# A change to a kernel

A Trainium2 kernel in raw Bass. Each change is traced through the code before it is run; then its result is given, and at the end why.

## The inputs

From the reference program:

~~~python
kernel_name = 'mk_conv_attn_hybrid_d2_conv_nchw128_r2_171883'
~~~

The reference program's inputs, by name, type and shape:

~~~text
x: float32 [4, 64, 32, 32]
L0_conv_wq: float32 [32, 64]
L0_conv_wk: float32 [32, 64]
L0_conv_wv: float32 [32, 64]
L0_conv_wo: float32 [64, 32]
L1_attn_Wq: float32 [64, 512]
L1_attn_Wk: float32 [64, 512]
L1_attn_Wv: float32 [64, 512]
L1_attn_Wo: float32 [512, 64]
L1_ffn_W: float32 [64, 64]
L1_ffn_V: float32 [64, 64]
L1_ffn_gamma: float32 [64]
L1_ffn_beta: float32 [64]
~~~

## The kernel

This version passes the check below. Parts that the changes do not touch are left out, as marked.

~~~python
import concourse.bass as bass
from concourse import mybir
from contextlib import ExitStack
B, C, N = 4, 64, 1024
MC = 32
H, D = 8, 64
P = 128
NT = N // P
CW = 512
NC = N // CW
TPC = CW // P
UNITS = B * H
# ... lines 13 to 18 stand in the diff
RESIDUAL_LIMIT = 2.0 ** -21
K_IDENT, K_AVG, K_MASK_T, K_MASK_R, K_DIFF = 0, 128, 256, 384, 512
CONST_COLS = 640
NEG = -1e30
class Sems:
    def __init__(self, sem, tag):
# ... lines 25 to 29 left out
        self.values = sem(f"{tag}_values_accumulated")
# ... lines 31 to 33 left out
        self.added = sem(f"{tag}_chunk_added")
        self.prep = sem(f"{tag}_prep_in_psum")
# ... lines 36 to 39 left out
class Phase:
    def __init__(self, causal, prep, dve_items):
        self.causal = causal
# ... lines 43 to 48 left out
        self.last = [max(i for i, it in enumerate(self.items) if it[0] == c) for c in range(NC)]
        self.first = [min(i for i, it in enumerate(self.items) if it[0] == c) for c in range(NC)]
        self.maxes = []
        for t in range(NT):
            keys = (t + 1) * P if causal else N
# ... lines 54 to 57 left out
        self.prep = prep
        self.nprep = prep + len(self.maxes) + 1
# ... lines 60 to 67 left out
def build(nc, x_cm, x_tm, conv_w, conv_proj, w_q, w_k, w_v, w_o, ffn, gb, const, out):
    f32, f16, bf16, i32 = mybir.dt.float32, mybir.dt.float16, mybir.dt.bfloat16, mybir.dt.int32
    ALU, ACT, AX = mybir.AluOpType, mybir.ActivationFunctionType, mybir.AxisListType.X
    ds = bass.ds
    CONV = Phase(causal=False, prep=6, dve_items={1, 4, 7, 10, 13})
    ATTN = Phase(causal=True, prep=2, dve_items={2, 6, 10})
    SCALE = float(D) ** -0.5
    ctx = ExitStack()
    with ctx:
        def sb(name, shape, dt=f32):
            return ctx.enter_context(nc.sbuf_tensor(name, shape, dt))
        def sem(name):
            return ctx.enter_context(nc.semaphore(name))
        xc = sb("x_channels", [C, B * N])
        tok = sb("tokens", [P, NT * B * C])
        cw = sb("conv_weights", [C, 3 * P])
        cproj = sb("conv_projection", [P, PO])
        wq = sb("w_q", [C, H * D])
        wk = sb("w_k", [C, H * D])
        wv = sb("w_v", [C, H * D])
        wo = sb("w_o", [P, H // 2, C])
        ffn_w = sb("ffn_weights", [P, 2, P])
        gbt = sb("gamma_beta", [P, 2])
        cst = sb("constants", [P, CONST_COLS])
# ... lines 92 to 94 left out
        wqT = sb("wq_pairs_T", [P, H // 2, P])
        wkT = sb("wk_pairs_T", [P, H // 2, P])
        wvT = sb("wv_pairs_T", [P, H // 2, P])
        a_hi = sb("qk_matrix_high", [P, H * P], f16)
        a_lo = sb("qk_matrix_low", [P, H * P], f16)
        proj = sb("attn_projection", [P, H * PO])
        cxs = sb("conv_keys", [P, B * N], f16)
        cxt = sb("conv_values", [P, B * NT * P], f16)
        xs = sb("attn_keys", [P, B * N], f16)
        xt = sb("attn_values", [P, B * NT * P], f16)
# ... lines 105 to 109 left out
        zs = sb("z", [P, NC, CW])
        rden = sb("reciprocal_denominators", [P, NC, TPC])
        cmx = [sb(f"conv_partial_max{i}", [P, NT, NC]) for i in range(2)]
        amx = [sb(f"attn_partial_max{i}", [P, NT, NC]) for i in range(2)]
# ... lines 114 to 122 stand in the diff
        t2T = sb("tokens_channels", [P, 2 * N])
        wx = sb("wx", [P, 2 * N])
        wx16 = sb("wx_fp16", [P, 2 * N], f16)
        v16 = sb("v_fp16", [P, P], f16)
        y16 = [sb(f"y_fp16_{i}", [P, 2, N + 1], f16) for i in range(2)]
        y32 = [sb(f"y_{i}", [P, 2, N + 1]) for i in range(2)]
        zsw = sb("pre_activation", [P, 4, CW])
        bst = sb("bn_stats", [P, 4, 6])
# ... lines 131 to 134 left out
        flag = sb("not_solved", [1, 2], i32)
        zseq = sb("seq_pre_activation", [P, 2])
        diff = zsw[:].rearrange("p k c -> p (k c)")
        outt = xh3T
# ... lines 139 to 145 stand in the diff
        s_cst = sem("constants_loaded")
        s_ffn = sem("ffn_loaded")
        s_init = sem("dve_constants_ready")
        s_pinit = sem("pool_constants_ready")
        s_wt = sem("transposed_weights_in_psum")
        s_wtc = sem("transposed_weights_copied")
        s_am = sem("qk_and_projection_matrices_in_psum")
        s_ahi = sem("qk_matrix_high_ready")
        s_amd = sem("attn_matrices_ready")
        s_chain = sem("dve_chain")
# ... lines 156 to 161 stand in the diff
        s_trd = sem("residual_transposes_copied")
        s_wxp = sem("wx_in_psum")
        s_bn1 = sem("bn_means_local")
        s_bn2 = sem("bn_mean_in_psum")
        s_bn3 = sem("bn_var_local")
        s_bn4 = sem("bn_var_in_psum")
        s_bn5 = sem("bn_affine_ready")
# ... lines 169 to 183 left out
        def by_head(t, r):
            return t[:].rearrange("p (g r c) -> p g r c", r=2, c=P)[:, :, r, :]
        def link(ins):
            CHAIN[0] += 1
            ins.then_inc(s_chain, 1)
            nc.vector.wait_ge(s_chain, CHAIN[0])
# ... lines 190 to 195 left out
        def pe_queries(ph, s, u, par, b, h, k):
# ... lines 197 to 200 left out
            nc.tensor.matmul(o[:], a_lo[:, ds(h * P, P)], r, start=False, stop=True).then_inc(s.prep, 1)
# ... lines 202 to 227 left out
        def pe_max_transpose(ph, s, u, par):
# ... lines 229 to 231 left out
            nc.tensor.transpose(pe_bank(ph, par, k)[0:NT, 0:P], m8[par][:], cst[:, K_IDENT:K_IDENT + P]) \
                .then_inc(s.prep, 1)
        def pe_scores(ph, s, u, par, keys, b, n, first_unit):
# ... lines 235 to 238 left out
            if n == 0:
                nc.tensor.wait_ge(s.maxrow, 16 * (u + 1))
                nc.tensor.wait_ge(s.prep_used, (u + 1) * ph.nprep)
# ... lines 242 to 245 left out
            ins = nc.tensor.matmul(o[:, off:CW], lhs, q_lo[par][:, lo:hi], start=False, stop=not diag)
            if diag:
                ins = nc.tensor.matmul(o[:, off:off + P], identbf[:], masks[:, 0, :], start=False, stop=True)
            ins.then_inc(s.scores, 1)
# ... lines 250 to 253 left out
        def pe_values(ph, s, u, values, b, n, first_unit):
            c, j, off, _ = ph.items[n]
            if n == ph.first[c] and not first_unit:
                nc.tensor.wait_ge(s.zcopied, u * NC + c - 1)
# ... lines 258 to 263 left out
            nc.tensor.matmul(ZT[c][:, off:CW], lhs, p_lo[:, q, off:CW], start=False,
                             stop=(n == ph.last[c])).then_inc(s.values, 1)
        def pe_project(ph, s, u, pr, c, first_unit):
            nc.tensor.wait_ge(s.zcopied, u * NC + c + 1)
            if not (first_unit and c == 0):
                nc.tensor.wait_ge(s.added, u * NC + c)
            for t in range(TPC):
                last = nc.tensor.matmul(PJ[:, t * PO:(t + 1) * PO], zs[:, c, t * P:(t + 1) * P], pr,
                                        start=True, stop=True)
            last.then_inc(s.projected, 1)
        def value_slots(ph):
# ... lines 275 to 291 stand in the diff
                    if prev is not None and n == proj_slot(ph, c) - ph.n:
                        pe_project(ph, s, u - 1, prev[2], c, prev[3])
        def pe_drain(ph, s, u, values, b, pr):
            for n in range(ph.n, ph.n + LAG):
                pe_values(ph, s, u, values, b, n - LAG, False)
            pe_project(ph, s, u, pr, NC - 1, False)
        def a_slot_steps(ph, n):
            if ph.causal:
                table = {0: range(0, 2)}
                for i in range(6):
                    table[2 + i] = range(2 + 2 * i, 4 + 2 * i)
                table[9] = range(14, 15)
            else:
                table = {0: range(0, 2), 1: range(2, 4), 2: range(4, 6)}
                for i in range(8):
# ... lines 307 to 312 stand in the diff
                    if h is not None:
                        pe_queries(ph, s, u, par, b, h, k)
                else:
                    pe_conv_prep(ph, s, u, par, k)
            elif k < ph.nprep - 1:
                pe_rowmax(ph, s, u, par, keys, b, k - ph.prep)
            else:
                pe_max_transpose(ph, s, u, par)
        def pr_of(h):
            return proj[:, ds(h * PO, PO)]
        def pe_attn_unit(u, par, last=False, first=False):
# ... lines 324 to 386 stand in the diff
                pe_attn_unit(2 + 2 * i, 0)
# ... lines 388 to 419 stand in the diff
                    pe.wait_ge(s_y, 4 * w + k + 1)
                    yp = y16[w % 2][:, k // 2, (k % 2) * CW:(k % 2) * CW + CW]
                    nc.tensor.matmul(banks[k][:], ident16[:], wx16[:, k * CW:(k + 1) * CW], start=True, stop=False)
                    nc.tensor.matmul(banks[k][:], v16[:], yp, start=False, stop=True).then_inc(s_v, 1)
            for w in range(FULL_SWEEPS):
                for k in range(4):
                    pe.wait_ge(s_y, 4 * (HALF_SWEEPS + w) + k + 1)
# ... lines 427 to 432 stand in the diff
            yl = y32[FULL_SWEEPS % 2]
            with pe.If(f > 0):
                with pe.Fori(0, N) as t:
                    pe.wait_ge(s_sy, t + 1)
                    nc.tensor.matmul(banks[6][:, 0:2], ffn_w[:, 1, :], yl[:, :, ds(t, 1)].rearrange("p a b -> p (a b)"),
                                     start=True, stop=True).then_inc(s_sv, 1)
        def act_item(ph, s, u, n, first_unit, scale):
            c, j, off, _ = ph.items[n]
# ... lines 441 to 445 left out
            if not (first_unit and n < P_RING):
                nc.scalar.wait_ge(s.values, g - P_RING + 1)
            o = ST[slot(ph, u, n, ST_RING)]
            e, q = slot(ph, u, n, E_RING), slot(ph, u, n, P_RING)
            nc.scalar.activation(e32[:, e, off:CW], o[:, off:CW], ACT.Exp, scale=scale).then_inc(s.probs32, 1)
            nc.scalar.activation(p_hi[:, q, off:CW], o[:, off:CW], ACT.Exp, scale=scale).then_inc(s.probs, 1)
        def act_cast(ph, s, u, par, k):
            nc.scalar.wait_ge(s.prep, u * ph.nprep + k + 1)
            src = MX[(par * ph.nprep + k) % MX_RING]
            if ph.causal:
                dst = q_hi[par][:, k * CW:(k + 1) * CW]
            elif k < 2:
                dst = cxs[:, u * N + k * CW:u * N + (k + 1) * CW]
            elif k < 4:
                dst = q_hi[par][:, (k - 2) * CW:(k - 1) * CW]
            else:
                dst = cxt[:, (u * NT + (k - 4) * TPC) * P:(u * NT + (k - 3) * TPC) * P]
            nc.scalar.activation(dst, src[:], ACT.Copy).then_inc(s.cast, 1)
        def act_zcopy(ph, s, u, c, first_unit):
            nc.scalar.wait_ge(s.values, u * ph.n + ph.last[c] + 1)
# ... lines 466 to 478 stand in the diff
                    if has_prev and n == zslot(ph, c) - ph.n:
# ... lines 480 to 516 stand in the diff
            for k in range(4):
                nc.scalar.activation(wx[:, k * CW:(k + 1) * CW], banks[k][:], ACT.Identity,
                                     scale=bwk[:, 5:6], bias=bwk[:, 6:7]).then_inc(s_wx, 1)
            act.wait_ge(s_wx, 4)
# ... lines 521 to 523 left out
            for w in range(HALF_SWEEPS):
                dst = y16[(w + 1) % 2] if w < HALF_SWEEPS - 1 else y32[0]
                for k in range(4):
# ... lines 527 to 529 left out
                    nc.scalar.activation(dst[:, k // 2, 1 + (k % 2) * CW:1 + (k % 2) * CW + CW],
                                         banks[k][:], ACT.Sigmoid).then_inc(s_y, 1)
            for w in range(FULL_SWEEPS):
                dst = y32[(w + 1) % 2]
# ... lines 534 to 545 left out
        def rest_item(eng, ph, s, u, n, first_unit):
# ... lines 547 to 549 left out
            if not (first_unit and n < P_RING):
                eng.wait_ge(s.values, g - P_RING + 1)
            e, q = slot(ph, u, n, E_RING), slot(ph, u, n, P_RING)
            rs, _ = ph.rest_wait(s, u, n)
            eng.tensor_tensor(out=p_lo[:, q, off:CW], in0=e32[:, e, off:CW], in1=p_hi[:, q, off:CW],
                              op=ALU.subtract).then_inc(rs, 1)
        def dve_a_step(ph, s, u, par, k):
            dve = nc.vector
            src = MX[(par * ph.nprep + k) % MX_RING]
            dve.wait_ge(s.prep, u * ph.nprep + k + 1)
            mxs = (amx if ph.causal else cmx)[par]
            if k < ph.prep:
                dve.wait_ge(s.cast, u * ph.prep + k + 1)
                if ph.causal:
                    a = q_hi[par][:, k * CW:(k + 1) * CW]
                    nc.vector.tensor_tensor(out=q_lo[par][:, k * CW:(k + 1) * CW], in0=src[:], in1=a,
                                            op=ALU.subtract).then_inc(s.prep_used, 1)
                elif k < 2:
                    a = cxs[64:96, u * N + k * CW:u * N + (k + 1) * CW]
                    nc.vector.memset(cxs[0:1, u * N + k * CW:u * N + (k + 1) * CW], 1.0)
                    nc.vector.tensor_tensor(out=a, in0=src[64:96, :], in1=a, op=ALU.subtract).then_inc(s.prep_used, 1)
                elif k < 4:
                    a = q_hi[par][:, (k - 2) * CW:(k - 1) * CW]
                    nc.vector.tensor_tensor(out=q_lo[par][:, (k - 2) * CW:(k - 1) * CW], in0=src[:], in1=a,
                                            op=ALU.subtract).then_inc(s.prep_used, 1)
                else:
                    g = (u * NT + (k - 4) * TPC) * P
                    a = cxt[:, g:g + CW].rearrange("p (t c) -> p t c", t=TPC)
                    nc.vector.memset(a[:, :, 0:1], 1.0)
                    nc.vector.tensor_tensor(out=a[:, :, 64:96], in0=src[:].rearrange("p (t c) -> p t c", t=TPC)[:, :, 64:96],
                                            in1=a[:, :, 64:96], op=ALU.subtract).then_inc(s.prep_used, 1)
            elif k < ph.nprep - 1:
                t, part, k0, w, diag = ph.maxes[k - ph.prep]
                nc.vector.reduce_max(mxs[:, t, part:part + 1], src[:, 0:w], AX).then_inc(s.prep_used, 1)
            else:
                nc.vector.tensor_scalar(mrow[par][:], src[0:NT, 0:P], -1.0, None, ALU.mult).then_inc(s.prep_used, 1)
        def dve_rowmax(ph, s, u, par):
            mxs = (amx if ph.causal else cmx)[par]
            nc.vector.wait_ge(s.prep_used, (u + 1) * ph.nprep - 1)
            nc.vector.reduce_max(m8[par][:], mxs[:], AX).then_inc(s.rowmax, 1)
        def dve_add(ph, s, u, b, c, first_unit):
            dve = nc.vector
            dve.wait_ge(s.projected, u * NC + c + 1)
            if not (first_unit and c == 0):
                dve.wait_ge(s.added, u * NC + c)
            pj = PJ[:, 0:TPC * PO].rearrange("p (t c) -> p t c", c=PO)
            nc.vector.reciprocal(rden[:, c, :], pj[:, :, C:PO].rearrange("p t c -> p (t c)")).then_inc(s.recip, 1)
            dve.wait_ge(s.recip, u * NC + c + 1)
            for t in range(TPC):
                dst = tok[:, ds(b * C + (c * TPC + t) * B * C, C)]
                last = nc.vector.scalar_tensor_tensor(out=dst, in0=pj[:, t, 0:C], scalar=rden[:, c, t:t + 1],
                                                      in1=dst, op0=ALU.mult, op1=ALU.add)
            last.then_inc(s.added, 1)
        def dve_drain(ph, s, u, b):
            for n in range(ph.n - REST_LAG, ph.n):
                if n in ph.dve_items:
                    rest_item(nc.vector, ph, s, u, n, False)
            dve_add(ph, s, u, b, NC - 1, False)
        def rowmax_slot(ph):
# ... lines 609 to 616 stand in the diff
                    if n == rowmax_slot(ph):
                        dve_rowmax(ph, s, u + 1, 1 - par)
                if n - REST_LAG in ph.dve_items:
                    rest_item(nc.vector, ph, s, u, n - REST_LAG, first)
                if has_prev and n - REST_LAG + ph.n in ph.dve_items:
                    rest_item(nc.vector, ph, s, u - 1, n - REST_LAG + ph.n, prev_first)
                for c in range(NC):
                    if n == add_slot(ph, c):
# ... lines 625 to 653 stand in the diff
            nc.vector.tensor_copy(ident16[:], cst[:, K_IDENT:K_IDENT + P])
            nc.vector.tensor_copy(identbf[:], cst[:, K_IDENT:K_IDENT + P])
            nc.vector.tensor_copy(masks[:].rearrange("p a c -> p (a c)"), cst[:, K_MASK_T:K_MASK_T + 2 * P]) \
                .then_inc(s_init, 1)
            for i in range(2):
                nc.vector.memset(amx[i][:], -3e38)
                nc.vector.memset(y16[i][:, :, 0:1], 0.0)
                nc.vector.memset(y32[i][:, :, 0:1], 0.0)
# ... lines 662 to 707 stand in the diff
            link(ins)
            nc.vector.bn_aggr(bmv[:], bst[:].rearrange("p k c -> p (k c)")).then_inc(s_bn1, 1)
            dve.wait_ge(s_bn1, 1)
            dve.wait_ge(s_bn2, 1)
            link(nc.vector.tensor_copy(bwk[:, 0:1], banks[4][:, 0:1]))
            link(nc.vector.tensor_tensor(out=bwk[:, 1:2], in0=bmv[:, 0:1], in1=bwk[:, 0:1], op=ALU.subtract))
            link(nc.vector.tensor_tensor(out=bwk[:, 1:2], in0=bwk[:, 1:2], in1=bwk[:, 1:2], op=ALU.mult))
            nc.vector.tensor_tensor(out=bwk[:, 2:3], in0=bwk[:, 1:2], in1=bmv[:, 1:2], op=ALU.add).then_inc(s_bn3, 1)
            dve.wait_ge(s_bn4, 1)
            link(nc.vector.tensor_scalar_add(bwk[:, 3:4], banks[5][:, 0:1], 1e-5))
            dve_rsqrt(bwk[:, 4:5], bwk[:, 3:4], bwk[:, 7:8], 1)
            dve.wait_ge(s_ffn, 32)
            link(nc.vector.tensor_tensor(out=bwk[:, 5:6], in0=bwk[:, 4:5], in1=gbt[:, 0:1], op=ALU.mult))
            link(nc.vector.tensor_tensor(out=bwk[:, 7:8], in0=bwk[:, 5:6], in1=bwk[:, 0:1], op=ALU.mult))
            nc.vector.tensor_tensor(out=bwk[:, 6:7], in0=gbt[:, 1:2], in1=bwk[:, 7:8],
# ... lines 723 to 728 stand in the diff
                    if w:
                        dve.wait_ge(s_y, 4 * (HALF_SWEEPS + w) + k + 1)
                    nc.vector.tensor_tensor(out=zsw[:, k, :], in0=banks[k][:], in1=wx[:, k * CW:(k + 1) * CW],
                                            op=ALU.add).then_inc(s_z, 1)
# ... lines 733 to 743 left out
            with dve.If(f > 0):
                nc.vector.memset(diff[:, 0:1], 0.0).then_inc(s_sy, 1)
                wx2 = wx[:].rearrange("p (a n) -> p a n", a=2)
                with dve.Fori(0, N) as t:
                    dve.wait_ge(s_sv, t + 1)
                    nc.vector.tensor_tensor(out=zseq[:], in0=banks[6][:, 0:2],
                                            in1=wx2[:, :, ds(t, 1)].rearrange("p a b -> p (a b)"),
                                            op=ALU.add).then_inc(s_sz, 1)
                dve.wait_ge(s_sy, N + 1)
            link(nc.vector.memset(diff[:, 0:1], 0.0))
            for a in range(2):
                nc.vector.tensor_tensor(out=outt[:, a * N:(a + 1) * N], in0=t2T[:, a * N:(a + 1) * N],
                                        in1=yb[:, a, 1:N + 1], op=ALU.add).then_inc(s_out, 1)
# ... lines 757 to 760 left out
        def _(pool):
# ... lines 762 to 764 left out
            with pool.Fori(0, (UNITS - 2) // 2) as i:
                pool_unit(ATTN, as_, 1 + 2 * i, False)
                pool_unit(ATTN, as_, 2 + 2 * i, False)
            pool_unit(ATTN, as_, UNITS - 1, False)
        def sp_maxrow(ph, s, u, par):
            nc.sync.wait_ge(s.prep_used, (u + 1) * ph.nprep)
# ... lines 771 to 783 stand in the diff
                sp_maxrow(CONV, cs, u, u % 2)
            sp_maxrow(ATTN, as_, 0, 0)
            with sp.Fori(0, (UNITS - 2) // 2) as i:
                sp_maxrow(ATTN, as_, 1 + 2 * i, 1)
                sp_maxrow(ATTN, as_, 2 + 2 * i, 0)
            sp_maxrow(ATTN, as_, UNITS - 1, 1)
            for a in range(2):
                sp.wait_ge(s_out, a + 1)
                sp.dma_start(out[a * P:(a + 1) * P, :], outt[:, a * N:(a + 1) * N]).then_inc(s_store, 16)
            sp.wait_ge(s_store, 32)
def kernel(x, L0_conv_wq, L0_conv_wk, L0_conv_wv, L0_conv_wo, L1_attn_Wq, L1_attn_Wk, L1_attn_Wv, L1_attn_Wo,
# ... lines 795 to 800 left out
    x_cm = np.ascontiguousarray(x.reshape(B, C, N))
    x_tm = np.ascontiguousarray(x_cm.reshape(B, C, NT, P).transpose(3, 2, 0, 1).reshape(P, NT * B * C))
# ... lines 803 to 812 left out
    const = np.zeros((P, CONST_COLS), f)
# ... lines 814 to 830 left out
~~~

## The check

Each version is built for the chip and then run in the instruction-level simulator with its race detector on. The run must end, and the outputs must be finite and agree with the reference within bounds. A version can fail by a data race, a semaphore race, a deadlock, NaN or inf, wrong values, a read of memory that it has not written, or a refusal by the build. The simulator fills memory that was never written with NaN and refuses most reads of bytes that still belong to an earlier tile.

## Change 1, to the kernel above

~~~diff
--- before.py
+++ after.py
@@ -13,6 +13,10 @@
 PO = C + 1
 ST_RING, MX_RING, P_RING, E_RING = 3, 2, 12, 6
 REST_LAG = 3
+KEYS_SLOT, KEYS_SLOT3 = 3, 9
+LN1_SLOT = 8
+LN3_SLOTS = (8, 9, 10)
+LN_EPS = 1e-5
 LAG = 5
 HALF_SWEEPS = 4
 FULL_SWEEPS = 7
@@ -114,9 +118,11 @@
         m8 = [sb(f"row_max{i}", [P, NT]) for i in range(2)]
         mrow = [sb(f"minus_max_rows{i}", [NT, P], f16) for i in range(2)]
         stats = sb("ln_stats", [P, NT, 6])
-        mv = sb("ln_mean_var", [P, NT, 2])
-        rstd = sb("ln_rstd", [P, NT])
-        nwt = sb("newton_scratch", [P, NT])
+        mv = sb("ln_mean_var", [P, NT * B, 2])
+        mv_one = sb("ln_mean_var_of_one_tile", [P, 2])
+        rstd = sb("ln_rstd", [P, NT * B])
+        var_eps = sb("ln_var_eps", [P, NT * B])
+        nwt = sb("newton_scratch", [P, NT * B])
         xh = sb("ln_out", [P, NT * C])
         xh3 = sb("ln3_tokens", [P, NT * B * C])
         xh3T = sb("ln3_channels", [P, 2 * N])
@@ -139,7 +145,7 @@
         banks = [ctx.enter_context(nc.psum_tensor(f"bank{i}", [P, CW], f32)) for i in range(8)]
         ST, MX, ZT, PJ = banks[0:3], banks[3:5], banks[5:7], banks[7]
         cs, as_ = Sems(sem, "conv"), Sems(sem, "attn")
-        s_x = sem("x_loaded")
+        s_x = [sem(f"x_loaded_{b}") for b in range(B)]
         s_cw = sem("conv_weights_loaded")
         s_tok = sem("tokens_loaded")
         s_w = sem("attn_weights_loaded")
@@ -156,6 +162,7 @@
         s_xt = sem("ln_values_ready")
         s_xtp = sem("ln_keys_in_psum")
         s_xs = sem("ln_keys_ready")
+        s_ln3 = sem("ln3_statistics")
         s_l3 = sem("ln3_ready")
         s_tr = sem("final_transposes_in_psum")
         s_trc = sem("final_transposes_copied")
@@ -275,17 +282,23 @@
             return LAG
         def proj_slot(ph, c):
             return ph.last[c] + LAG + 3
-        def pe_unit(ph, s, u, par, keys, values, b, pr, prev, nxt, first):
+        def pe_unit(ph, s, u, par, keys, values, b, pr, prev, nxt, first, keys_slot=None, keys_batch=None):
             for n in range(ph.n):
                 if nxt is not None and n == 0:
-                    nxt(n)
+                    nxt(n, 0)
                 pe_scores(ph, s, u, par, keys, b, n, first)
                 if nxt is not None and n > 0:
-                    nxt(n)
+                    nxt(n, 0)
                 if n >= LAG:
                     pe_values(ph, s, u, values, b, n - LAG, first)
                 elif prev is not None:
                     pe_values(ph, s, u - 1, prev[0], prev[1], n - LAG + ph.n, prev[3])
+                if nxt is not None:
+                    nxt(n, 1)
+                if n == keys_slot:
+                    pe_xs_transposes(keys_batch)
+                if keys_slot is not None and n == keys_slot + 2:
+                    nc.tensor.wait_ge(s_xs, keys_batch + 1)
                 for c in range(NC):
                     if n == proj_slot(ph, c):
                         pe_project(ph, s, u, pr, c, first)
@@ -307,6 +320,10 @@
                     table[3 + i] = range(6 + 2 * i, 8 + 2 * i)
                 table[12] = range(22, 23)
             return table.get(n, range(0))
+        def half_of(steps, n, half):
+            if n == 0:
+                return [] if half else list(steps)
+            return list(steps)[1:] if half else list(steps)[:1]
         def pe_a_step(ph, s, u, par, keys, b, h, k):
             if k < ph.prep:
                 if ph.causal:
@@ -324,63 +341,72 @@
             b, h = u // H, u % H
             v = u + 1
             bn, hn = v // H, v % H
-            nxt = None if last else (lambda n: [pe_a_step(ATTN, as_, v, 1 - par, xs, bn, hn, k)
-                                                for k in a_slot_steps(ATTN, n)])
+            nxt = None if last else (lambda n, half: [pe_a_step(ATTN, as_, v, 1 - par, xs, bn, hn, k)
+                                                      for k in half_of(a_slot_steps(ATTN, n), n, half)])
             prev = None
             if not first:
                 w = u - 1
                 prev = (xt, w // H, pr_of(w % H), isinstance(w, int) and w == 0)
-            pe_unit(ATTN, as_, u, par, xs, xt, b, pr_of(h), prev, nxt, first)
+            pe_unit(ATTN, as_, u, par, xs, xt, b, pr_of(h), prev, nxt, first,
+                    KEYS_SLOT3 if first else None, B - 1)
         def pe_xs_transposes(b):
             pe = nc.tensor
             pe.wait_ge(s_xt, b + 1)
-            pe.wait_ge(s_xs, b) if b else None
-            if b == 0:
-                pe.wait_ge(s_amd, 1)
-            o = PT16
+            pe.wait_ge(cs.added, (b + 2) * NC - 1 if b < B - 2 else B * NC)
+            if b:
+                pe.wait_ge(s_xs, b)
             for t in range(NT):
-                last = nc.tensor.transpose(o[:, t * P:(t + 1) * P], xt[:, (b * NT + t) * P:(b * NT + t + 1) * P],
+                last = nc.tensor.transpose(PT16[:, t * P:(t + 1) * P], xt[:, (b * NT + t) * P:(b * NT + t + 1) * P],
                                            ident16[:])
             last.then_inc(s_xtp, 1)
         PT16 = PJ[:].bitcast(f16)
         @block.tensor
         def _(pe):
-            pe.wait_ge(s_cst, 16)
-            pe.wait_ge(s_w, 64)
-            diffm = cst[0:C, K_DIFF:K_DIFF + P]
-            for i, w in enumerate((wq, wk, wv)):
-                for p in range(H // 2):
-                    last = nc.tensor.matmul(banks[i][:, p * P:(p + 1) * P], w[:, p * P:(p + 1) * P], diffm,
-                                            start=True, stop=True)
-                last.then_inc(s_wt, 1)
-            pe.wait_ge(s_wtc, 3)
-            for h in range(H):
-                r = C * (h % 2)
-                o = banks[3 + h % 2][:, (h // 2) * P:(h // 2 + 1) * P]
-                nc.tensor.matmul(o, wqT[r:r + C, h // 2, :], wkT[r:r + C, h // 2, :], start=True, stop=True)
-            for h in range(H):
-                r = C * (h % 2)
-                last = nc.tensor.matmul(banks[5 + h % 2][:, (h // 2) * C:(h // 2 + 1) * C], wvT[r:r + C, h // 2, :],
-                                        wo[r:r + C, h // 2, :], start=True, stop=True)
-            last.then_inc(s_am, 1)
-            pe.wait_ge(s_x, 16)
             pe.wait_ge(s_cw, 32)
+            for b in range(B):
+                pe.wait_ge(s_x[b], 16)
+                if b == 0:
+                    for k in range(CONV.prep):
+                        pe_a_step(CONV, cs, 0, 0, cxs, 0, None, k)
+                    for k in range(CONV.prep, CONV.prep + 4):
+                        pe_a_step(CONV, cs, 0, 0, cxs, 0, None, k)
+                    pe.wait_ge(s_cst, 16)
+                    pe.wait_ge(s_w, 64)
+                    for i, w in enumerate((wq, wk, wv)):
+                        for p in range(H // 2):
+                            last = nc.tensor.matmul(banks[i][:, p * P:(p + 1) * P], w[:, p * P:(p + 1) * P],
+                                                    cst[0:C, K_DIFF:K_DIFF + P], start=True, stop=True)
+                        last.then_inc(s_wt, 1)
+                    for k in range(CONV.prep + 4, CONV.nprep - 1):
+                        pe_a_step(CONV, cs, 0, 0, cxs, 0, None, k)
+                    pe.wait_ge(s_wtc, 3)
+                    for h in range(H):
+                        r = C * (h % 2)
+                        nc.tensor.matmul(banks[h % 2][:, (h // 2) * P:(h // 2 + 1) * P], wqT[r:r + C, h // 2, :],
+                                         wkT[r:r + C, h // 2, :], start=True, stop=True)
+                    for h in range(H):
+                        r = C * (h % 2)
+                        last = nc.tensor.matmul(banks[5 + h % 2][:, (h // 2) * C:(h // 2 + 1) * C],
+                                                wvT[r:r + C, h // 2, :], wo[r:r + C, h // 2, :],
+                                                start=True, stop=True)
+                    last.then_inc(s_am, 1)
+                    pe_a_step(CONV, cs, 0, 0, cxs, 0, None, CONV.nprep - 1)
             pe.wait_ge(s_init, 1)
             pe.wait_ge(s_amd, 1)
-            for k in range(CONV.nprep):
-                pe_a_step(CONV, cs, 0, 0, cxs, 0, None, k)
             for u in range(B):
-                nxt = None if u == B - 1 else (lambda n, v=u + 1: [pe_a_step(CONV, cs, v, v % 2, cxs, v, None, k)
-                                                                   for k in a_slot_steps(CONV, n)])
+                if u < B - 1:
+                    def nxt(n, half, v=u + 1):
+                        for k in half_of(a_slot_steps(CONV, n), n, half):
+                            pe_a_step(CONV, cs, v, v % 2, cxs, v, None, k)
+                else:
+                    def nxt(n, half):
+                        for k in half_of(a_slot_steps(ATTN, n), n, half):
+                            pe_a_step(ATTN, as_, 0, 0, xs, 0, 0, k)
                 prev = (cxt, u - 1, cproj[:], u - 1 == 0) if u else None
-                pe_unit(CONV, cs, u, u % 2, cxs, cxt, u, cproj[:], prev, nxt, u == 0)
+                pe_unit(CONV, cs, u, u % 2, cxs, cxt, u, cproj[:], prev, nxt, u == 0,
+                        KEYS_SLOT if u >= 2 else None, u - 2)
             pe_drain(CONV, cs, B - 1, cxt, B - 1, cproj[:])
-            pe.wait_ge(cs.added, B * NC)
-            for b in range(B):
-                pe_xs_transposes(b)
-            pe.wait_ge(s_xs, B)
-            for k in range(ATTN.nprep):
-                pe_a_step(ATTN, as_, 0, 0, xs, 0, 0, k)
+            pe_xs_transposes(2)
             pe_attn_unit(0, 0, first=True)
             with pe.Fori(0, (UNITS - 2) // 2) as i:
                 pe_attn_unit(1 + 2 * i, 1)
@@ -388,32 +414,31 @@
             pe_attn_unit(UNITS - 1, 1, last=True)
             pe_drain(ATTN, as_, UNITS - 1, xt, B - 1, pr_of(H - 1))
             pe.wait_ge(as_.added, UNITS * NC)
-            idt = cst[:, K_IDENT:K_IDENT + P]
+            def transposes(src, k):
+                for t in range(TPC):
+                    g = ((k % 2) * TPC + t) * B * C + (k // 2) * P
+                    last = nc.tensor.transpose(banks[4 + k][:, t * P:(t + 1) * P], src[:, g:g + P],
+                                               cst[:, K_IDENT:K_IDENT + P])
+                return last
             for k in range(4):
-                for t in range(TPC):
-                    tile = (k % 2) * TPC + t
-                    g = tile * B * C + (k // 2) * P
-                    last = nc.tensor.transpose(banks[k][:, t * P:(t + 1) * P], tok[:, g:g + P], idt)
-                last.then_inc(s_tr, 1)
-            pe.wait_ge(s_l3, 1)
-            for k in range(4):
-                for t in range(TPC):
-                    tile = (k % 2) * TPC + t
-                    g = tile * B * C + (k // 2) * P
-                    last = nc.tensor.transpose(banks[4 + k][:, t * P:(t + 1) * P], xh3[:, g:g + P], idt)
-                last.then_inc(s_tr, 1)
+                pe.wait_ge(s_l3, k + 1)
+                transposes(xh3, k).then_inc(s_tr, 1)
             pe.wait_ge(s_ffn, 32)
             for k in range(4):
                 pe.wait_ge(s_trc, k + 1)
-                pe.wait_ge(s_trd, k + 1)
                 nc.tensor.matmul(banks[k][:], ffn_w[:, 0, :], xh3T[:, k * CW:(k + 1) * CW],
                                  start=True, stop=True).then_inc(s_wxp, 1)
+            for k in range(2, 4):
+                transposes(tok, k).then_inc(s_tr, 1)
             pe.wait_ge(s_bn1, 1)
             nc.tensor.matmul(banks[4][:, 0:1], cst[:, K_AVG:K_AVG + P], bmv[:, 0:1],
                              start=True, stop=True).then_inc(s_bn2, 1)
             pe.wait_ge(s_bn3, 1)
             nc.tensor.matmul(banks[5][:, 0:1], cst[:, K_AVG:K_AVG + P], bwk[:, 2:3],
                              start=True, stop=True).then_inc(s_bn4, 1)
+            pe.wait_ge(s_bn5, 1)
+            for k in range(2):
+                transposes(tok, k).then_inc(s_tr, 1)
             pe.wait_ge(s_wx16, 1)
             for w in range(HALF_SWEEPS):
                 for k in range(4):
@@ -427,6 +452,7 @@
                     yp = y32[w % 2][:, k // 2, (k % 2) * CW:(k % 2) * CW + CW]
                     nc.tensor.matmul(banks[k][:], ffn_w[:, 1, :], yp, start=True, stop=True).then_inc(s_v, 1)
             pe.wait_ge(s_dm, 1)
+            pe.wait_ge(s_trd, 4)
             nc.tensor.transpose(banks[4][0:1, 0:P], dmax[:, 0:1], cst[:, K_IDENT:K_IDENT + P]).then_inc(s_dmt, 1)
             pe.wait_ge(s_flag, 1)
             f = pe.value_load(flag[0:1, 0:1], min_val=0, max_val=1)
@@ -466,13 +492,23 @@
             nc.scalar.activation(zs[:, c, :], ZT[c][:], ACT.Copy).then_inc(s.zcopied, 1)
         def zslot(ph, c):
             return ph.last[c] + LAG - 1
-        def act_unit(ph, s, u, par, first, prev_first, has_prev, nxt, scale):
+        def act_xs_copy(b):
+            nc.scalar.wait_ge(s_xtp, b + 1)
+            nc.scalar.activation(xs[:, b * N:(b + 1) * N], PT16, ACT.Copy).then_inc(s_xs, 1)
+        def act_unit(ph, s, u, par, first, prev_first, has_prev, nxt, scale, keys_slot=None, keys_batch=None,
+                     first_attn=False):
             for n in range(ph.n):
                 if nxt:
                     for k in a_slot_steps(ph, n):
                         if k < ph.prep:
                             act_cast(ph, s, u + 1, 1 - par, k)
+                if first_attn:
+                    for k in a_slot_steps(ATTN, n):
+                        if k < ATTN.prep:
+                            act_cast(ATTN, as_, 0, 0, k)
                 act_item(ph, s, u, n, first, scale)
+                if n == keys_slot:
+                    act_xs_copy(keys_batch)
                 for c in range(NC):
                     if n == zslot(ph, c):
                         act_zcopy(ph, s, u, c, first)
@@ -480,37 +516,36 @@
                         act_zcopy(ph, s, u - 1, c, prev_first)
         @block.scalar
         def _(act):
-            act.dma_start(xc[:].rearrange("c (b n) -> c b n", b=B), x_cm.rearrange("b c n -> c b n")).then_inc(s_x, 16)
+            act.dma_start(cst[:], const).then_inc(s_cst, 16)
+            act.dma_start(tok[:], x_tm).then_inc(s_tok, 16)
             for i, (t, src) in enumerate(((wq, w_q), (wk, w_k), (wv, w_v))):
                 act.dma_start(t[:], src).then_inc(s_w, 16)
             act.dma_start(wo[:], w_o.rearrange("(g p) c -> p g c", p=P)).then_inc(s_w, 16)
-            act.wait_ge(s_wt, 3)
+            for k in range(CONV.prep):
+                act_cast(CONV, cs, 0, 0, k)
             for t, bk in ((wqT, 0), (wkT, 1), (wvT, 2)):
+                act.wait_ge(s_wt, bk + 1)
                 nc.scalar.activation(t[:].rearrange("p g c -> p (g c)"), banks[bk][:], ACT.Copy).then_inc(s_wtc, 1)
             act.wait_ge(s_am, 1)
             for r in range(2):
-                nc.scalar.activation(by_head(a_hi, r), banks[3 + r][:].rearrange("p (g c) -> p g c", c=P), ACT.Copy)
+                nc.scalar.activation(by_head(a_hi, r), banks[r][:].rearrange("p (g c) -> p g c", c=P), ACT.Copy)
                 ins = nc.scalar.activation(proj[:].rearrange("p (g r c) -> p g r c", r=2, c=PO)[:, :, r, 0:C],
                                            banks[5 + r][:, 0:H // 2 * C].rearrange("p (g c) -> p g c", c=C), ACT.Copy)
             ins.then_inc(s_ahi, 1)
-            for k in range(CONV.prep):
-                act_cast(CONV, cs, 0, 0, k)
             for u in range(B):
-                act_unit(CONV, cs, u, u % 2, u == 0, u == 1, u > 0, u < B - 1, 1.0)
+                act_unit(CONV, cs, u, u % 2, u == 0, u == 1, u > 0, u < B - 1, 1.0,
+                         KEYS_SLOT if u >= 2 else None, u - 2, first_attn=u == B - 1)
             act_zcopy(CONV, cs, B - 1, NC - 1, False)
-            for b in range(B):
-                act.wait_ge(s_xtp, b + 1)
-                nc.scalar.activation(xs[:, b * N:(b + 1) * N], PT16, ACT.Copy).then_inc(s_xs, 1)
-            for k in range(ATTN.prep):
-                act_cast(ATTN, as_, 0, 0, k)
-            act_unit(ATTN, as_, 0, 0, True, False, False, True, SCALE)
+            act_xs_copy(2)
+            act.wait_ge(cs.values, B * CONV.n)
+            act_unit(ATTN, as_, 0, 0, True, False, False, True, SCALE, KEYS_SLOT3, B - 1)
             with act.Fori(0, (UNITS - 2) // 2) as i:
                 act_unit(ATTN, as_, 1 + 2 * i, 1, False, True, True, True, SCALE)
                 act_unit(ATTN, as_, 2 + 2 * i, 0, False, False, True, True, SCALE)
             act_unit(ATTN, as_, UNITS - 1, 1, False, False, True, False, SCALE)
             act_zcopy(ATTN, as_, UNITS - 1, NC - 1, False)
             for k in range(4):
-                act.wait_ge(s_tr, 5 + k)
+                act.wait_ge(s_tr, 1 + k)
                 nc.scalar.activation(xh3T[:, k * CW:(k + 1) * CW], banks[4 + k][:], ACT.Copy).then_inc(s_trc, 1)
             act.wait_ge(s_bn5, 1)
             act.wait_ge(s_wxp, 4)
@@ -609,8 +644,15 @@
             return 8 if ph.causal else 11
         def add_slot(ph, c):
             return ph.last[c] + LAG + 3
-        def dve_unit(ph, s, u, par, b, bprev, first, prev_first, has_prev, nxt):
+        def dve_unit(ph, s, u, par, b, bprev, first, prev_first, has_prev, nxt, ln1=None, first_attn=False):
             for n in range(ph.n):
+                if first_attn:
+                    for k in a_slot_steps(ATTN, n):
+                        dve_a_step(ATTN, as_, 0, 0, k)
+                    if n == rowmax_slot(ATTN):
+                        dve_rowmax(ATTN, as_, 0, 0)
+                if ph.causal and n == LN3_SLOTS[1]:
+                    nc.vector.wait_ge(s_ln3, 3 * u + 1)
                 if nxt:
                     for k in a_slot_steps(ph, n):
                         dve_a_step(ph, s, u + 1, 1 - par, k)
@@ -625,29 +667,55 @@
                         dve_add(ph, s, u, b, c, first)
                     if has_prev and n == add_slot(ph, c) - ph.n:
                         dve_add(ph, s, u - 1, bprev, c, prev_first)
+                if ln1 is not None and ln1[1] <= n < ln1[1] + LN_STEPS:
+                    dve_ln1(ln1[0], n - ln1[1])
+                if ph.causal and n in LN3_SLOTS:
+                    dve_ln3_stats(u, LN3_SLOTS.index(n))
         def dve_rsqrt(r, v, w, n):
             link(nc.vector.tensor_scalar(r.bitcast(i32), v.bitcast(i32), -0.5, 1597463007.0, ALU.mult, ALU.add))
-            for _ in range(4):
-                link(nc.vector.tensor_tensor(out=w, in0=r, in1=r, op=ALU.mult))
-                link(nc.vector.tensor_tensor(out=w, in0=w, in1=v, op=ALU.mult))
-                link(nc.vector.tensor_scalar(w, w, -0.5, 1.5, ALU.mult, ALU.add))
-                link(nc.vector.tensor_tensor(out=r, in0=r, in1=w, op=ALU.mult))
-        def dve_layernorm(b, dst, eps):
-            for t in range(NT):
-                g = (t * B + b) * C
-                ins = nc.vector.bn_stats(stats[:, t, :], tok[:, g:g + C])
-            link(ins)
-            for t in range(NT):
-                ins = nc.vector.bn_aggr(mv[:, t, :], stats[:, t, :])
-            link(ins)
-            link(nc.vector.tensor_scalar_add(nwt2[:], mv[:, :, 1:2].rearrange("p t c -> p (t c)"), eps))
-            dve_rsqrt(rstd[:], nwt2[:], nwt[:], NT)
-            for t in range(NT):
-                g = (t * B + b) * C
-                ins = nc.vector.tensor_scalar(dst(t), tok[:, g:g + C], mv[:, t, 0:1], rstd[:, t:t + 1],
-                                              ALU.subtract, ALU.mult)
-            link(ins)
-        nwt2 = sb("ln_var_eps", [P, NT])
+            for _ in range(3):
+                link(nc.vector.tensor_tensor(out=w, in0=r, in1=v, op=ALU.mult))
+                link(nc.vector.scalar_tensor_tensor(out=w, in0=w, scalar=-0.5, in1=r, op0=ALU.mult, op1=ALU.mult))
+                link(nc.vector.scalar_tensor_tensor(out=r, in0=w, scalar=1.5, in1=r, op0=ALU.add, op1=ALU.mult))
+        LN_STEPS = 6
+        def dve_ln1(b, step):
+            x3 = xh[:].rearrange("p (t c) -> p t c", c=C)
+            v3 = xt[:, b * NT * P:(b + 1) * NT * P].rearrange("p (t c) -> p t c", c=P)
+            if step == 0:
+                nc.vector.wait_ge(cs.added, (b + 1) * NC)
+                for t in range(NT):
+                    ins = nc.vector.bn_stats(stats[:, t, :], tok[:, (t * B + b) * C:(t * B + b + 1) * C])
+                link(ins)
+            elif step == 1:
+                for t in range(NT):
+                    ins = nc.vector.bn_aggr(mv[:, t, :], stats[:, t, :])
+                link(ins)
+                link(nc.vector.tensor_scalar_add(var_eps[:, 0:NT], mv[:, 0:NT, 1:2].rearrange("p t c -> p (t c)"), LN_EPS))
+            elif step == 2:
+                dve_rsqrt(rstd[:, 0:NT], var_eps[:, 0:NT], nwt[:, 0:NT], NT)
+            elif step == 3:
+                for t in range(NT):
+                    ins = nc.vector.tensor_scalar(xh[:, t * C:(t + 1) * C], tok[:, (t * B + b) * C:(t * B + b + 1) * C],
+                                                  mv[:, t, 0:1], rstd[:, t:t + 1], ALU.subtract, ALU.mult)
+                link(ins)
+            elif step == 4:
+                link(nc.vector.tensor_copy(v3[:, :, 0:C], x3))
+            else:
+                link(nc.vector.tensor_tensor(out=v3[:, :, C:P], in0=x3, in1=v3[:, :, 0:C], op=ALU.subtract))
+                nc.vector.memset(v3[:, :, 0:1], 1.0)
+                nc.vector.memset(v3[:, :, C:C + 1], 0.0).then_inc(s_xt, 1)
+        def dve_ln3_stats(u, part):
+            b, t = (u // H + B - 1) % B, u % NT
+            if part == 0:
+                if not (isinstance(u, int) and u == 0):
+                    nc.vector.wait_ge(as_.added, u * NC)
+                nc.vector.bn_stats(stats[:, 0, :], tok[:, ds(t * (B * C) + b * C, C)]).then_inc(s_ln3, 1)
+            elif part == 1:
+                nc.vector.bn_aggr(mv_one[:], stats[:, 0, :]).then_inc(s_ln3, 1)
+            else:
+                nc.vector.wait_ge(s_ln3, 3 * u + 2)
+                nc.vector.tensor_copy(mv[:, ds(t * B + b, 1), :].rearrange("p a c -> p (a c)"),
+                                      mv_one[:]).then_inc(s_ln3, 1)
         @block.vector
         def _(dve):
             dve.wait_ge(s_cst, 16)
@@ -662,46 +730,45 @@
             pj3 = proj[:].rearrange("p (h c) -> p h c", c=PO)
             link(nc.vector.memset(pj3[:, :, C:PO], 0.0))
             link(nc.vector.memset(pj3[0:1, :, C:PO], 1.0))
-            dve.wait_ge(s_ahi, 1)
-            for r in range(2):
-                ins = nc.vector.tensor_tensor(out=by_head(a_lo, r), in0=banks[3 + r][:].rearrange("p (g c) -> p g c", c=P),
-                                              in1=by_head(a_hi, r), op=ALU.subtract)
-            ins.then_inc(s_amd, 1)
             dve.wait_ge(s_tok, 16)
             for k in range(CONV.nprep):
                 if k == CONV.nprep - 1:
                     dve_rowmax(CONV, cs, 0, 0)
                 dve_a_step(CONV, cs, 0, 0, k)
+            dve.wait_ge(s_ahi, 1)
+            for r in range(2):
+                ins = nc.vector.tensor_tensor(out=by_head(a_lo, r), in0=banks[r][:].rearrange("p (g c) -> p g c", c=P),
+                                              in1=by_head(a_hi, r), op=ALU.subtract)
+            ins.then_inc(s_amd, 1)
             for u in range(B):
-                dve_unit(CONV, cs, u, u % 2, u, u - 1, u == 0, u == 1, u > 0, u < B - 1)
+                dve_unit(CONV, cs, u, u % 2, u, u - 1, u == 0, u == 1, u > 0, u < B - 1,
+                         ln1=(u - 1, LN1_SLOT) if u else None, first_attn=u == B - 1)
             dve_drain(CONV, cs, B - 1, B - 1)
-            dve.wait_ge(cs.added, B * NC)
-            for b in range(B):
-                dve_layernorm(b, lambda t: xh[:, t * C:(t + 1) * C], 1e-5)
-                x3 = xh[:].rearrange("p (t c) -> p t c", c=C)
-                v3 = xt[:, b * NT * P:(b + 1) * NT * P].rearrange("p (t c) -> p t c", c=P)
-                link(nc.vector.tensor_copy(v3[:, :, 0:C], x3))
-                link(nc.vector.tensor_tensor(out=v3[:, :, C:P], in0=x3, in1=v3[:, :, 0:C], op=ALU.subtract))
-                nc.vector.memset(v3[:, :, 0:1], 1.0)
-                nc.vector.memset(v3[:, :, C:C + 1], 0.0).then_inc(s_xt, 1)
-            for k in range(ATTN.nprep):
-                if k == ATTN.nprep - 1:
-                    dve_rowmax(ATTN, as_, 0, 0)
-                dve_a_step(ATTN, as_, 0, 0, k)
-            dve_unit(ATTN, as_, 0, 0, 0, 0, True, False, False, True)
+            dve_unit(ATTN, as_, 0, 0, 0, 0, True, False, False, True, ln1=(B - 1, 1))
             with dve.Fori(0, (UNITS - 2) // 2) as i:
                 dve_unit(ATTN, as_, 1 + 2 * i, 1, (1 + 2 * i) // H, (2 * i) // H, False, True, True, True)
                 dve_unit(ATTN, as_, 2 + 2 * i, 0, (2 + 2 * i) // H, (1 + 2 * i) // H, False, False, True, True)
             dve_unit(ATTN, as_, UNITS - 1, 1, B - 1, B - 1, False, False, True, False)
             dve_drain(ATTN, as_, UNITS - 1, B - 1)
             dve.wait_ge(as_.added, UNITS * NC)
-            for b in range(B):
-                dve_layernorm(b, lambda t: xh3[:, (t * B + b) * C:(t * B + b + 1) * C], 1e-5)
+            dve.wait_ge(s_ln3, 3 * UNITS)
+            for t in range(NT):
+                ins = nc.vector.bn_stats(stats[:, t, :], tok[:, (t * B + B - 1) * C:(t + 1) * B * C])
+            link(ins)
+            for t in range(NT):
+                ins = nc.vector.bn_aggr(mv[:, t * B + B - 1, :], stats[:, t, :])
+            link(ins)
+            link(nc.vector.tensor_scalar_add(var_eps[:], mv[:, :, 1:2].rearrange("p t c -> p (t c)"), LN_EPS))
+            dve_rsqrt(rstd[:], var_eps[:], nwt[:], NT * B)
+            for k in range(4):
+                for t in range((k % 2) * TPC, (k % 2 + 1) * TPC):
+                    for b in range(2 * (k // 2), 2 * (k // 2) + 2):
+                        g = t * B + b
+                        ins = nc.vector.tensor_scalar(xh3[:, g * C:(g + 1) * C], tok[:, g * C:(g + 1) * C],
+                                                      mv[:, g, 0:1], rstd[:, g:g + 1], ALU.subtract, ALU.mult)
+                ins.then_inc(s_l3, 1)
             dve.wait_ge(s_ffn, 32)
-            nc.vector.tensor_copy(v16[:], ffn_w[:, 1, :]).then_inc(s_l3, 1)
-            for k in range(4):
-                dve.wait_ge(s_tr, k + 1)
-                nc.vector.tensor_copy(t2T[:, k * CW:(k + 1) * CW], banks[k][:]).then_inc(s_trd, 1)
+            nc.vector.tensor_copy(v16[:], ffn_w[:, 1, :])
             for k in range(4):
                 dve.wait_ge(s_wxp, k + 1)
                 ins = nc.vector.bn_stats(bst[:, k, :], banks[k][:])
@@ -723,6 +790,9 @@
                                     op=ALU.subtract).then_inc(s_bn5, 1)
             dve.wait_ge(s_wx, 4)
             nc.vector.tensor_copy(wx16[:], wx[:]).then_inc(s_wx16, 1)
+            for i, k in enumerate((2, 3, 0, 1)):
+                dve.wait_ge(s_tr, 5 + i)
+                nc.vector.tensor_copy(t2T[:, k * CW:(k + 1) * CW], banks[4 + k][:]).then_inc(s_trd, 1)
             for w in range(FULL_SWEEPS):
                 for k in range(4):
                     dve.wait_ge(s_v, 4 * (HALF_SWEEPS + w) + k + 1)
@@ -771,13 +841,10 @@
             nc.sync.dma_start(q_hi[par][0:1, :], mrow[par][:]).then_inc(s.maxrow, 16)
         @block.sync
         def _(sp):
-            sp.dma_start(cst[:], const).then_inc(s_cst, 16)
             sp.dma_start(cw[:], conv_w).then_inc(s_cw, 16)
+            for b in range(B):
+                sp.dma_start(xc[:, b * N:(b + 1) * N], x_cm[b]).then_inc(s_x[b], 16)
             sp.dma_start(cproj[:], conv_proj).then_inc(s_cw, 16)
-            for t in range(NT):
-                pass
-            sp.dma_start(tok[:].rearrange("p (t b c) -> p t b c", t=NT, b=B)[:, :, :, :].rearrange("p t b c -> p (t b c)"),
-                         x_tm).then_inc(s_tok, 16)
             sp.dma_start(ffn_w[:], ffn).then_inc(s_ffn, 16)
             sp.dma_start(gbt[:], gb).then_inc(s_ffn, 16)
             for u in range(B):
~~~

### Trace

1. Diff in order.
   - Constants: slot numbers are added.
   - SBUF: `mv`, `rstd` and `nwt` grow to 32 tiles; `mv_one` and `var_eps` are new.
   - Semaphores: `s_x` becomes a list of 4; `s_ln3` is new.
   - `pe_unit`: steps of the next unit split by `half_of`; key transposes into bank 7 are added.
   - PE start-up: conv prep is interleaved with weight products in banks 0-2, then 0/1 and 5/6.
   - Last conv unit: prepares attention unit 0.
   - PE tail: transposes use banks 4-7 twice.
   - ACT: DMA order, casts and key copies move.
   - DVE: `dve_rsqrt`, `dve_ln1`, `dve_ln3_stats`, a later `a_lo` and the tail change.
   - SP: `xc` is loaded per batch.

2. Start-up on PE. CONV has 16 items and `nprep` = 6+16+1 = 23. PE waits `s_cw` 32 (both DMAs, the full total) and `s_x[0]` 16, then runs steps 0-9 in banks 3/4. It waits `s_cst` and `s_w` 64, fills banks 0-2, runs steps 10-21, waits `s_wtc` 3, writes banks 0/1 and 5/6, increments `s_am`, and runs step 22.
   Do these block each other? ACT does six casts, then copies on `s_wt` 1, 2, 3, then waits `s_am`. DVE runs all 23 steps and only then waits `s_ahi`. Step 22 needs DVE's row maximum, which waits for 22 uses, and DVE is not yet held by `s_ahi`. There is no cycle.

3. Do the moved bank numbers clash? The second products overwrite banks 0/1 after `pe.wait_ge(s_wtc, 3)`. ACT reads `banks[r]`, and DVE subtracts from `banks[r]` after `s_ahi`. PE starts scores in ST banks only after `pe.wait_ge(s_amd, 1)`. Producer and consumers now all use 0/1.

4. Is anything read before it is ready, now that `s_init` comes later? Step 22 uses `cst`, with `s_cst` already waited for. The bodies of `pe_conv_prep` and `pe_rowmax` are left out. Every DVE step follows DVE's own constants, and `ident16` and `masks` appear in printed lines only after `s_init`.

5. `half_of`: slot 0 gives everything in half 0; other slots give the first step, then the rest. Step order is preserved. DVE slot n handles the same steps before its rest item n-3, and PE values n-5 need rests from DVE slot n-2, so PE does not wait on a later DVE slot.

6. Key transposes share bank 7 with the projections. `pe_drain` projects only c=1, so `last[0]` is 7 in CONV; projections fall at slot 15 and at slot 7 of the next unit.
   At u=2 slot 3, b=0 waits `cs.added` ≥ 3: unit 0's two and unit 1's first, exactly those issued. At u=3, b=1 waits 5, also exact. b=2 and b=3 wait 8. PE waits `s_xs` at slot 5, before the projection at 7. In attention unit 0 the transposes sit at slot 9, the wait at slot 11 precedes the project loop, and the first projection is at 3+8 = 11. Bank 7 is handed over each time.

7. `s_xt` supply: `dve_ln1(u-1)` runs in slots 8-13 of units 1-3. Its `cs.added` wait of (b+1)*2 is met by the add at slot 7. Batch 3 runs in slots 1-6 of attention unit 0, ahead of slot 9. ACT at u=2 slot 3 does the key copy before the zcopy, which waits for PE slot 4, so PE's slot 5 wait is reachable.

8. Attention steps in conv unit 3: ATTN `nprep` = 2+12+1 = 15. Steps 0 and 1 run at slot 0, before `pe_scores` and its `prep_used` wait. Could they overwrite a bank still being read?
   Conv unit 3's step 22 used MX[(23+22)%2] = bank 4, and attention step 1 uses bank 4. That DVE read is issued in unit 2 slot 12. DVE's rest item 10 follows at slot 13, and PE values for item 10 at slot 15 consume it. VectorE's queue is strict FIFO, as the Trainium skill says under PSUM, so the earlier read is over. `rest_wait` itself is only partly visible. Step 0 uses bank 3, whose last reader (step 21) precedes the row maximum that step 22 needs.
   `xs` batch 0 is present, because PE waited `s_xs` 1 in unit 2. `q_hi[0]` was last read by unit 2's scores, ahead of these steps on PE, and the cast waits `as_.prep`.

9. Lost barrier before attention unit 0. P and E rings: ACT now has `act.wait_ge(cs.values, B * CONV.n)`, 64. Pool's and DVE's rests follow ACT's new items. ST banks: `pe_drain` consumed all conv probabilities. ZT: its last projection waited `zcopied` 8. These cover the reuse.

10. LN3 statistics. Unit u handles batch (u//8+3)%4 and tile u%8. u=0 touches batch 3 (provisional), u=8 batch 0 tile 0, u=31 batch 2 tile 7. At u=8 slot 8 the wait is `as_.added` ≥ 16, and unit 7's second add was at slot 7 of unit 8.
    Part 1 is preceded by the wait 3u+1 at slot 9; part 2 waits 3u+2. The next unit's overwrite of `stats` follows that. Unit 0's `dve_ln1` finished with `stats` and `mv` at slot 6, linked. The total is 96 = 3*32, waited for; batch 3 is then recomputed. Largest offset: 7*256+192+64 = 2048, in bounds.

11. `dve_rsqrt`: w = r·v, then −0.5·w·r, then (w+1.5)·r, which is the same Newton step. Three steps take a seed error near 3.4% to about 2e-3, 5e-6 and then fp32 rounding. Each is linked, so no stale read arises.

12. Tail. `s_l3` k+1 covers tiles and batches matching `transposes(xh3, k)`. ACT copies banks 4-7 on `s_tr` 1-4. PE waits `s_trc` 4 before reusing 6, 7, 4 and 5. Token transposes k=2,3 give `s_tr` 5,6; k=0,1 come after `s_bn5`, when the reads of banks 4/5 are done, giving 7,8. DVE's order (2,3,0,1) with 5+i matches.
    Is `v16` unsignalled? Its PE reader waits `s_wx16`, on a later DVE instruction. Bank 4's `dmax` transpose waits `s_trd` 4, and that also protects bank 6.

13. No fault was found. The riskiest new access is attention step 1 writing bank 4 before unit 3's `prep_used` wait; it closes through `rest_item(nc.vector, ph, s, u, n - REST_LAG, first)` at slot 13 and PE's use of that item. The bank 7 sharing closes with `pe.wait_ge(cs.added, ...)`. Residual doubt lies in hidden waits and runtime-offset operands. The forecast is a pass.

Verdict before the run: it passes the check (chance of passing: 79 in 100).

### Result

The version passed the check.

## Why change 1 passed

A near version deadlocked:

~~~text
DeadlockException: Deadlock detected!
simulate(): machine quiescent with 11 timeline(s) still parked — deadlock:
  Core 0: DVE waits for an instruction of its own.
  The program has branches, so an instruction said to be still to come may never run.
  Core 0: DVE is stuck at I-3920 (BNStats, kernel.py:711): attn_chunk_added (Sem124) is 0 and must be >= 1. DVE I-3935 (TensorScalarPtr, kernel.py:635) would add 1, but comes 10 instructions after this wait, on the same engine; 7 more instructions would add to it.
[cut]
~~~

From that version to this one:

~~~diff
--- before.py
+++ after.py
@@ -708,5 +708,6 @@
             b, t = (u // H + B - 1) % B, u % NT
             if part == 0:
-                nc.vector.wait_ge(as_.added, max_one(u))
+                if not (isinstance(u, int) and u == 0):
+                    nc.vector.wait_ge(as_.added, u * NC)
                 nc.vector.bn_stats(stats[:, 0, :], tok[:, ds(t * (B * C) + b * C, C)]).then_inc(s_ln3, 1)
             elif part == 1:
@@ -716,6 +717,4 @@
                 nc.vector.tensor_copy(mv[:, ds(t * B + b, 1), :].rearrange("p a c -> p (a c)"),
                                       mv_one[:]).then_inc(s_ln3, 1)
-        def max_one(u):
-            return u * NC if not (isinstance(u, int) and u == 0) else 1
         @block.vector
         def _(dve):
~~~

The easiest place to break was the first trip of the new statistics in attention unit 0. `dve_ln3_stats(u, 0)` runs on DVE at slot 8, and the increments of `as_.added` come from `dve_add` on that same engine. A wait there may ask only for adds that stand earlier in DVE's own stream.

The passing version skips the wait when `u` is the integer 0, and otherwise asks for `u * NC`, which is 2u. By slot 8 of unit u, both adds of unit u-1 have been issued: c=0 inside that unit, c=1 at slot `add_slot(ph, c) - ph.n` of unit u. So 2u is always reachable.

In the near version `max_one(u)` gave 1 for u=0. DVE parked at the `BNStats` with `attn_chunk_added` at 0, needing 1. The message puts the next increment 10 instructions later on the same engine: the add of unit 0's chunk 0, at slot `last[0] + LAG + 3` = 11. The rule, that an in-order engine cannot wait for its own later instruction, is shown by the message.

Skipping the wait is safe for the values: unit 0 reads batch 3, which the tail recomputes after `dve.wait_ge(s_ln3, 3 * UNITS)`.

The trace in hindsight. Step 10 decided it: it checks the `as_.added` wait at u=8 against an add already issued, and notes that u=0 is provisional. It does not spell out that the wait is skipped at u=0, the exact point where the near version hung.

Step 6 is right that `last[0]` is 7 in CONV, but it shortens the argument. Because `pe_drain` leaves c=0 out, `last[0] + LAG + 3` must be below the 16 slots of the unit, so `last[0]` is at most 7; chunk 0 has 8 of the 16 items, so it is at least 7.

Steps 4 and 8 leaned on left-out bodies, `pe_conv_prep` and `rest_wait`. The result settles the doubt about hidden waits and runtime offsets for the simulator; the chip was not run.

To carry over. When a wait is added on an engine that also makes the increments, compare its threshold on the first trip with the increments already issued earlier in that engine's stream.
